# A change to a kernel

A Trainium2 kernel in Tile for eight cores. Each change is traced through the code before it is run; then its result is given, and at the end why.

## The reference

~~~python
import numpy as np
import jax
import jax.numpy as jnp
def _softmax(x, axis=-1):
    return jax.nn.softmax(x, axis=axis)
def _gelu(x):
    return jax.nn.gelu(x, approximate=True)
def _silu(x):
    return jax.nn.silu(x)
def _sigmoid(x):
    return jax.nn.sigmoid(x)
def _layernorm(x, axis=-1, eps=1e-05):
    m = jnp.mean(x, axis=axis, keepdims=True)
    v = jnp.var(x, axis=axis, keepdims=True)
    return (x - m) / jnp.sqrt(v + eps)
def _scatter_add(tgt, idx, src, axis=0):
    return tgt.at[idx].add(src)
def _segment_sum(src, seg, n):
    return jax.ops.segment_sum(src, seg, n)
kernel_name = 'mk_prb_d1_jaxref_r4_e9536c'
def setup_float32(seed: int=0):
    np.random.seed(seed)
    _w = jnp.asarray
    def _L0_attn_setup():
        import jax, jax.numpy as jnp
        import numpy as np
        D_MODEL = 256
        N_HEADS = 16
        D_HEAD = D_MODEL // N_HEADS
        B, T = (2, 512)
        EPS = 1e-05
        key = jax.random.key(0)
        ks = jax.random.split(key, 5)
        s = 1.0 / np.sqrt(D_MODEL)
        return {'x': jax.random.normal(ks[0], (B, T, D_MODEL), dtype=jnp.float32), 'W_q': jax.random.normal(ks[1], (D_MODEL, D_MODEL), dtype=jnp.float32) * s, 'W_k': jax.random.normal(ks[2], (D_MODEL, D_MODEL), dtype=jnp.float32) * s, 'W_v': jax.random.normal(ks[3], (D_MODEL, D_MODEL), dtype=jnp.float32) * s, 'W_o': jax.random.normal(ks[4], (D_MODEL, D_MODEL), dtype=jnp.float32) * s, 'gn_weight': jnp.ones((D_MODEL,), dtype=jnp.float32), 'gn_bias': jnp.zeros((D_MODEL,), dtype=jnp.float32)}
    _L0_attn_in = _L0_attn_setup()
    def _L0_ffn_setup():
        import jax, jax.numpy as jnp
        import numpy as np
        D, H, O, E, TOPK = (256, 1024, 256, 8, 2)
        B, L = (2, 512)
        ROUTE_SCALE = 1.0
        key = jax.random.key(0)
        ks = jax.random.split(key, 7)
        gb = float(np.sqrt(6.0 / (E + D)))
        return {'x': jax.random.normal(ks[0], (B, L, D), dtype=jnp.float32), 'gate_w': jax.random.uniform(ks[1], (E, D), jnp.float32, -gb, gb), 'gate_b': jnp.zeros((E,), jnp.float32), 'w1': jax.random.normal(ks[2], (E, D, H), jnp.float32) * 0.02, 'b1': jnp.zeros((E, H), jnp.float32), 'w2': jax.random.normal(ks[3], (E, H, O), jnp.float32) * 0.02, 'b2': jnp.zeros((E, O), jnp.float32)}
    _L0_ffn_in = _L0_ffn_setup()
    _d = {'L0_attn_x': _L0_attn_in['x'], 'L0_attn_W_q': _L0_attn_in['W_q'], 'L0_attn_W_k': _L0_attn_in['W_k'], 'L0_attn_W_v': _L0_attn_in['W_v'], 'L0_attn_W_o': _L0_attn_in['W_o'], 'L0_attn_gn_weight': _L0_attn_in['gn_weight'], 'L0_attn_gn_bias': _L0_attn_in['gn_bias'], 'L0_ffn_gate_w': _L0_ffn_in['gate_w'], 'L0_ffn_gate_b': _L0_ffn_in['gate_b'], 'L0_ffn_w1': _L0_ffn_in['w1'], 'L0_ffn_b1': _L0_ffn_in['b1'], 'L0_ffn_w2': _L0_ffn_in['w2'], 'L0_ffn_b2': _L0_ffn_in['b2']}
    _x0 = _d['L0_attn_x']
    _d['L0_attn_x'] = jax.random.normal(jax.random.fold_in(jax.random.key(0), 1), (4, 1024, 256), dtype=_x0.dtype)
    del _x0
    return _d
def reference_float32(L0_attn_x, L0_attn_W_q, L0_attn_W_k, L0_attn_W_v, L0_attn_W_o, L0_attn_gn_weight, L0_attn_gn_bias, L0_ffn_gate_w, L0_ffn_gate_b, L0_ffn_w1, L0_ffn_b1, L0_ffn_w2, L0_ffn_b2):
    def _L0_attn_ref(x, W_q, W_k, W_v, W_o, gn_weight, gn_bias):
        import jax, jax.numpy as jnp
        import numpy as np
        D_MODEL = 256
        N_HEADS = 16
        D_HEAD = D_MODEL // N_HEADS
        B, T = (2, 512)
        EPS = 1e-05
        b, t, dm = x.shape
        h, dh = (N_HEADS, D_HEAD)
        gammas = 1.0 - 2.0 ** (-5.0 - jnp.arange(h, dtype=jnp.float32))
        q = (x @ W_q.T).reshape(b, t, h, dh)
        k = (x @ W_k.T).reshape(b, t, h, dh)
        v = (x @ W_v.T).reshape(b, t, h, dh)
        idx = jnp.arange(t)
        diff = idx[:, None] - idx[None, :]
        pow_ = jnp.maximum(diff, 0).astype(jnp.float32)
        decay = jnp.where(diff >= 0, gammas[:, None, None] ** pow_, 0.0)
        scale = jnp.sqrt(jnp.float32(dh))
        attn = jnp.einsum('bihd,bjhd->bhij', q, k) * decay[None] / scale
        y = jnp.einsum('bhij,bjhd->bihd', attn, v)
        mean = y.mean(axis=(1, 3), keepdims=True)
        var = y.var(axis=(1, 3), keepdims=True)
        yn = (y - mean) / jnp.sqrt(var + EPS)
        yn = yn.reshape(b, t, dm) * gn_weight + gn_bias
        return yn @ W_o.T
    def _L0_ffn_ref(x, gate_w, gate_b, w1, b1, w2, b2):
        import jax, jax.numpy as jnp
        import numpy as np
        D, H, O, E, TOPK = (256, 1024, 256, 8, 2)
        B, L = (2, 512)
        ROUTE_SCALE = 1.0
        Bb, Ll, Dd = x.shape
        N = Bb * Ll
        x_flat = x.reshape(N, Dd)
        logits = x_flat @ gate_w.T + gate_b
        probs = jax.nn.softmax(logits * ROUTE_SCALE, axis=-1)
        topk_vals, topk_idx = jax.lax.top_k(probs, TOPK)
        dense_gate = jnp.zeros((N, E), probs.dtype).at[jnp.arange(N)[:, None], topk_idx].set(topk_vals)
        h = jax.nn.relu(jnp.einsum('nd,edh->neh', x_flat, w1) + b1)
        y = jnp.einsum('neh,eho->neo', h, w2) + b2
        out_flat = jnp.einsum('ne,neo->no', dense_gate, y)
        return out_flat.reshape(Bb, Ll, O)
    x = L0_attn_x
    xn = _layernorm(x, axis=-1)
    x = x + _L0_attn_ref(xn, L0_attn_W_q, L0_attn_W_k, L0_attn_W_v, L0_attn_W_o, L0_attn_gn_weight, L0_attn_gn_bias) + _L0_ffn_ref(xn, L0_ffn_gate_w, L0_ffn_gate_b, L0_ffn_w1, L0_ffn_b1, L0_ffn_w2, L0_ffn_b2)
    return x
_drawn_inputs = setup_float32
def setup_float32(seed=0):
    import zlib
    import numpy as np
    out = dict(_drawn_inputs(seed))
    spreads = {'L0_attn_gn_weight': (1.0, 0.2),
     'L0_attn_gn_bias': (0.0, 0.1),
     'L0_ffn_gate_b': (0.0, 0.721),
     'L0_ffn_b1': (0.0, 0.474),
     'L0_ffn_b2': (0.0, 0.1)}
    factors = {}
    for name, (base, spread) in spreads.items():
        noise = np.random.default_rng([zlib.crc32(name.encode()), seed]).standard_normal(out[name].shape)
        drawn = base * np.exp(spread * noise) if base else spread * noise
        out[name] = jnp.asarray(drawn.astype(out[name].dtype))
    for name, factor in factors.items():
        out[name] = (out[name] * factor).astype(out[name].dtype)
    return out
def setup_inputs():
    return {k: jnp.asarray(v).astype(jnp.bfloat16) for k, v in setup_float32(0).items()}
def reference(**inputs):
    out = reference_float32(**{k: v.astype(jnp.float32) for k, v in inputs.items()})
    return jax.tree.map(lambda v: v.astype(jnp.bfloat16), out)
~~~

## The kernel

This version passes the check below. Lines that stand in the diff are not repeated here, as marked.

~~~python
import math
from contextlib import ExitStack
import ml_dtypes
import numpy as np
from concourse import bass, mybir
from concourse.libnrt import PhysicalAddress, logical_to_physical_core_id, get_dma_mask_from_physical
BF = mybir.dt.bfloat16
F32 = mybir.dt.float32
OP = mybir.AluOpType
ACTF = mybir.ActivationFunctionType
ET = mybir.EngineType
EPS = 1e-5
NE, H = 8, 1024
def input_shard_spec():
    return {"L0_attn_x": (("core_a", "core_b"), "hbm", None)}
def _tables():
    h = np.arange(16)
    lng = np.log(1.0 - 2.0 ** (-5.0 - h.astype(np.float64)))
    p = np.arange(128)
    f = {}
    hp = np.stack([p // 16, 8 + p // 16], 1)
    f["lng"] = lng[hp]
    f["nlng"] = -lng[hp]
    tok = (np.arange(4)[None, :] * 128 + p[:, None]).astype(np.float64)
    f["dktok"] = np.exp(-tok[:, :, None] * lng[None, None, :]).reshape(128, 64)
    f["par"] = np.stack([(p // 16) % 2 == 0, (p // 16) % 2 == 1], 1).astype(np.float64)
    bd = (p[:, None] // 16 == p[None, :] // 16).astype(np.float64)
    f["bd"] = bd
    f["sid"] = (np.arange(8)[None, :] * 128 + p[:, None]).astype(np.float64)
    f["bd32"] = bd / 32.0
    f["bdg"] = np.concatenate([bd * np.exp(512 * lng[hp[:, g]])[:, None] for g in range(2)], 1)
    off, cols, n = {}, [], 0
    for k, v in f.items():
        off[k] = (n, n + v.shape[1])
        n += v.shape[1]
        cols.append(v)
    fp = np.concatenate(cols, 1).astype(np.float32)
    b = {}
# ... lines 39 to 45 stand in the diff
        n += v.shape[1]
        bcols.append(v)
    return fp, off, np.concatenate(bcols, 1).astype(ml_dtypes.bfloat16), boff
def kernel(tc, ins, outs):
    nc = tc.nc
    ctx = ExitStack()
    with ctx:
        _body(ctx, tc, nc, ins, outs[0])
def _peer(arm, r):
    k = logical_to_physical_core_id(arm.logical - arm.logical % 8 + r, arm.node_id_4)
    pa = PhysicalAddress.from_phys(k, node_id=arm.node_id_4)
    return pa, get_dma_mask_from_physical(arm.pa.phys, pa.phys)
def _body(ctx, tc, nc, ins, out):
    fp, fo, bp, bo = _tables()
    cp = ctx.enter_context(tc.sbuf_pool(name="const", bufs=1))
    wk = ctx.enter_context(tc.sbuf_pool(name="work", bufs=3))
# ... lines 62 to 68 stand in the diff
    stin = cp.tile([128, 4], F32, name="stin")
    st = cp.tile([128, 4], F32, name="st")
    gat = cp.tile([128, 4, 8, 256], BF, name="gat")
    ot = cp.tile([128, 4, 256], BF, name="ot")
    cc = ctx.enter_context(tc.collective(
        replica_groups=[list(range(8))], sems=6, shared_outs=[sin[:], stin[:], gat[:]]))
    ctx.enter_context(tc.manual_schedule(engines={ET.PE, ET.Activation, ET.DVE, ET.Pool, ET.SP}))
    fdr = nc.inline_tensor(fp, name="ftab")
    bdr = nc.inline_tensor(bp, name="btab")
    xs = cp.tile([128, 4, 256], BF, name="xs")
    xd = ins["L0_attn_x"][0].rearrange("(t p) d -> p t d", p=128)
    for i in range(2):
        nc.sync.dma_start(out=xs[:, 2 * i:2 * i + 2], in_=xd[:, 2 * i:2 * i + 2])
    cb = cp.tile([128, bp.shape[1]], BF, name="cb")
    nc.scalar.dma_start(out=cb[:], in_=bdr[:, :])
    vg = cp.tile([16, 128], BF, name="vg")
    nc.scalar.dma_start(out=vg[:], in_=ins["L0_ffn_gate_w"][:, :].rearrange("e (c p) -> (e c) p", p=128))
    wn = cp.tile([128, 4, 2, 256], BF, name="wn")
    gb = cp.tile([128, 8], BF, name="gb")
    cf = cp.tile([128, fp.shape[1]], F32, name="cf")
    def loadw(en, i):
        k = "L0_attn_W_" + "qkvo"[i]
# ... lines 91 to 99 stand in the diff
    ident = B("ident")
    vn = cp.tile([128, 128], BF, name="vn")
    nc.vector.memzero(vn[:])
    it = cp.tile([128, 512], F32, name="it")
# ... lines 104 to 109 stand in the diff
    for k, r0 in [("L0_attn_gn_weight", 96), ("L0_attn_gn_bias", 98)]:
        nc.gpsimd.dma_start(out=vn[r0:r0 + 2, :], in_=ins[k][:].rearrange("(c p) -> c p", p=128))
    nc.gpsimd.iota(iota8[:], pattern=[[1, 8]], base=0, channel_multiplier=0, allow_small_or_imprecise_dtypes=True)
    nc.gpsimd.iota(io2[:], pattern=[[2, 1024]], base=0, channel_multiplier=0, allow_small_or_imprecise_dtypes=True)
    w1 = cp.tile([128, NE, 2, H], BF, name="w1")
    w2 = cp.tile([128, NE, 8, 256], BF, name="w2")
    for e in range(NE):
        nc.sync.dma_start(out=w1[:, e], in_=ins["L0_ffn_w1"][e].rearrange("(k p) h -> p k h", p=128))
        nc.sync.dma_start(out=w2[:, e], in_=ins["L0_ffn_w2"][e].rearrange("(c p) o -> p c o", p=128))
    ones = cp.tile([128, 128], BF, name="ones")
    nc.vector.memset(ones[:], 1.0)
    eps = cp.tile([128, 1], F32, name="eps")
    nc.vector.memset(eps[:], EPS)
    M = cp.tile([128, 6, 8], BF, name="M")
    nc.vector.memzero(M[:])
    ge = cp.tile([128, 8, 9], F32, name="ge")
    nc.vector.memzero(ge[:])
    vp = cp.tile([128, 4, 8, 3, 16], BF, name="vp")
    nc.gpsimd.memzero(vp[:])
    nc.gpsimd.memzero(zsend[:])
    xg = cp.tile([128, 2, 1536], BF, name="xg")
    nc.gpsimd.memzero(xg[:, :, 1024:1536])
    yg = cp.tile([128, 2, 1536], BF, name="yg")
    nc.gpsimd.memzero(yg[:, :, 0:512])
    yes = []
    for i in range(2):
        yes.append(cp.tile([128, 2, 512], BF, name="ye%d" % i))
# ... lines 137 to 144 stand in the diff
    bs = cp.tile([128, 4, 6], F32, name="bs")
    mv = cp.tile([128, 4, 2], F32, name="mv")
    rstd = cp.tile([128, 4], F32, name="rstd")
    xn = cp.tile([128, 4, 256], BF, name="xn")
    xT = cp.tile([128, 2, 512], BF, name="xT")
    xnT = cp.tile([128, 2, 512], BF, name="xnT")
    dq = cp.tile([128, 2, 512], F32, name="dq")
    dk = cp.tile([128, 2, 512], F32, name="dk")
    wT = cp.tile([128, 4, 2, 256], BF, name="wT")
    A_, V_ = nc.scalar.copy, nc.vector.tensor_copy
    def turn(src, dst, i, cpy):
        pt = bank("ptx", "b", (128, 2, 256), BF)
        for k in range(2):
            for t in range(2):
                nc.tensor.transpose(pt[:, k, t * 128:(t + 1) * 128], src[:, 2 * i + t, k * 128:(k + 1) * 128], ident)
        cpy(out=dst[:, :, i * 256:(i + 1) * 256], in_=pt[:])
    def turnw(i, tag):
        pt = bank("pt", tag, (128, 2, 256), BF)
        for m in range(2):
            for k in range(2):
                nc.tensor.transpose(pt[:, k, m * 128:(m + 1) * 128], wn[:, i, m, k * 128:(k + 1) * 128], ident)
        A_(out=wT[:, i], in_=pt[:])
    for t in range(4):
        nc.vector.bn_stats(out=bs[:, t], in_=xs[:, t])
    for t in range(4):
        nc.vector.bn_aggr(out=mv[:, t], in_=bs[:, t])
    pvg = bank("pvg", "s0", (128, 16), BF)
    turn(xs, xT, 0, A_)
    nc.tensor.transpose(pvg[:], vg[:], ident[0:16, 0:16])
    gwT = cp.tile([128, 8, 2], BF, name="gwT")
    A_(out=gwT[:], in_=pvg[:].rearrange("p (e k) -> p e k", k=2))
    turn(xs, xT, 1, V_)
    nc.scalar.activation(out=rstd[:], in_=mv[:, :, 1], func=ACTF.Ln, bias=eps[:])
    nc.scalar.activation(out=rstd[:], in_=rstd[:], func=ACTF.Exp, scale=-0.5)
    gw = gwT[:].rearrange("p e k -> p k e")
    pl = bank("pl", "y", (128, 5, 8))
    for k in range(2):
        nc.tensor.matmul(pl[:, 4], lhsT=ones[:], rhs=gw[:, k], start=k == 0, stop=k == 1)
# ... lines 183 to 195 stand in the diff
    lg = cp.tile([128, 4, 8], F32, name="lg")
    lm = cp.tile([128, 4, 8], F32, name="lm")
    G = cp.tile([128, 8], F32, name="G")
# ... lines 199 to 206 stand in the diff
    for t in range(4):
        nc.vector.max(out=m8[:, t], in_=lg[:, t])
    for t in range(4):
        nc.vector.max_index(out=i8[:, t], in_max=m8[:, t], in_values=lg[:, t])
    i8f = cp.tile([128, 8], F32, name="i8f")
    nc.vector.tensor_tensor(out=i8f[:, 0:8:2], in0=i8[:, :, 0], in1=i8[:, :, 1], op=OP.min)
    nc.vector.tensor_tensor(out=i8f[:, 1:8:2], in0=i8[:, :, 0], in1=i8[:, :, 1], op=OP.max)
    oh = cp.tile([128, 8, 8], F32, name="oh")
    gt = cp.tile([128, 8, 8], F32, name="gt")
    io_b = iota8[:].unsqueeze(1).to_broadcast([128, 8, 8])
    i8_b = i8f[:].unsqueeze(2).to_broadcast([128, 8, 8])
    nc.vector.tensor_tensor(out=oh[:], in0=io_b, in1=i8_b, op=OP.is_equal)
    Mp = cp.tile([128, 4, 8], BF, name="Mp")
# ... lines 220 to 233 stand in the diff
    tid = cp.tile([128, 8], F32, name="tid")
    prs = cp.tile([128, 8, 10], F32, name="prs")
    gm = cp.tile([128, 8, 8], F32, name="gm")
    gs = cp.tile([128, 8], F32, name="gs")
    PT = cp.tile([128, 8, 512], BF, name="PT")
    def gates():
        nc.vector.tensor_sub(out=ex[:], in0=lg[:], in1=bc(m8[:, :, 0]))
        nc.scalar.activation(out=ex[:], in_=ex[:], func=ACTF.Exp)
        nc.vector.reduce_sum(out=sm[:], in_=ex[:], axis=mybir.AxisListType.X)
        nc.vector.reciprocal(out=sm[:], in_=sm[:])
        V_(out=rt[:, :, 0:2], in_=B("tokp").rearrange("p (t s) -> p t s", s=2))
        nc.vector.tensor_mul(out=rt[:, :, 2:10], in0=ex[:], in1=bc(sm[:]))
        nc.vector.tensor_tensor(out=ge[:, :, 0:8], in0=F("sid").unsqueeze(2).to_broadcast([128, 8, 8]),
                                in1=pps[:, 0].unsqueeze(1).to_broadcast([128, 8, 8]), op=OP.is_ge)
    def slots():
        pr = bank("pr", "y", (128, 8, 10))
        for b in range(8):
            for t in range(4):
                nc.tensor.matmul(pr[:, b], lhsT=P[:, t, b * 128:(b + 1) * 128], rhs=rt[:, t], start=t == 0, stop=t == 3,
                                 skip_group_check=True)
        V_(out=prs[:], in_=pr[:])
        nc.vector.tensor_add(out=tid[:], in0=prs[:, :, 0], in1=prs[:, :, 1])
        nc.vector.tensor_sub(out=gm[:], in0=ge[:, :, 0:8], in1=ge[:, :, 1:9])
# ... lines 257 to 263 stand in the diff
    kd = cp.tile([128, 2, 512], BF, name="kd")
    kt = cp.tile([128, 4, 256], BF, name="kt")
    def proj(i, g, name):
        pq = bank(name, "b")
        for k in range(2):
            nc.tensor.matmul(pq[:], lhsT=wT[:, i, k, g * 128:(g + 1) * 128], rhs=xnT[:, k], start=k == 0, stop=k == 1)
        return pq
    def qproj(g):
        pq = proj(0, g, "pq")
        nc.vector.scalar_tensor_tensor(out=qd[:, g], in0=pq[:], scalar=0.25, in1=dq[:, g], op0=OP.mult, op1=OP.mult)
        for par in range(2):
            (nc.gpsimd if g else nc.vector).tensor_scalar(
                out=qp[:, g, :, par], in0=qd[:, g].rearrange("p (c i) -> p c i", c=4),
                scalar1=F("par")[:, par:par + 1], scalar2=None, op0=OP.mult)
    def kproj(g):
        pk = proj(1, g, "pk")
# ... lines 280 to 286 stand in the diff
        pkv = pkvs[t]
        nc.vector.tensor_mul(out=kt[:, t].rearrange("p (h d) -> p h d", h=16),
# ... lines 289 to 296 stand in the diff
    sd = cp.tile([128, 2, 4], F32, name="sd")
    slm = cp.tile([128, 4, 2, 8], F32, name="slm")
    nc.vector.tensor_mul(out=slm[:], in0=oh[:].rearrange("p (t s) e -> p t s e", s=2),
                         in1=pps[:, 1:5].unsqueeze(2).to_broadcast([128, 4, 2, 8]))
    nc.vector.reduce_sum(out=sl[:], in_=slm[:].rearrange("p t s e -> p (t s) e"), axis=mybir.AxisListType.X)
    nc.vector.scalar_tensor_tensor(out=sd[:, 0], in0=sl[:, 0:8:2], scalar=-1.0, in1=sl[:, 1:8:2], op0=OP.mult, op1=OP.subtract)
    nc.vector.tensor_sub(out=sd[:, 1], in0=sl[:, 1:8:2], in1=sl[:, 0:8:2])
    pgs = [bank("pg%d" % i, "s%d" % i) for i in range(4)]
    P = cp.tile([128, 4, 1024], BF, name="P")
    yT = cp.tile([128, 2, 512], BF, name="yT")
    P2 = yT[:].rearrange("p a b -> p (a b)")
    ad = cp.tile([128, 3, 1024], F16, name="ad")
    regs = cp.tile([1, 8, 2], mybir.dt.int32, name="regs")
    for t in range(3):
        nc.scalar.activation(out=ad[:, t], in_=io2[:], func=ACTF.Abs, bias=sd[:, 0, t:t + 1])
    nc.vector.tensor_scalar(out=P[:, 3], in0=io2[:], scalar1=0.5, scalar2=sl[:, 6:7], op0=OP.mult, op1=OP.is_equal)
    nc.vector.tensor_scalar(out=P2, in0=io2[:], scalar1=0.5, scalar2=sl[:, 7:8], op0=OP.mult, op1=OP.is_equal)
    V_(out=regs[:, :, 0], in_=pps[0:1, 0])
    nc.vector.tensor_scalar(out=regs[:, :, 1], in0=pps[0:1, 5], scalar1=1.0, scalar2=None, op0=OP.max)
    nc.vector.tensor_add(out=P[:, 3], in0=P[:, 3], in1=P2)
    for n_, t in enumerate((3, 0, 1, 2)):
        if t < 3:
            nc.vector.tensor_scalar(out=P[:, t], in0=ad[:, t], scalar1=sd[:, 1, t:t + 1], scalar2=None, op0=OP.is_equal)
            if t:
                kvout(t - 1)
        for i in range(4):
            nc.tensor.matmul(pgs[i][:], lhsT=xn[:, t, i % 2 * 128:(i % 2 + 1) * 128],
# ... lines 324 to 341 stand in the diff
                                 rhs=vp[:, j, 4 * g:4 * g + 4, 0:3:2, :], start=j == 0, stop=j == c)
        if c < 3:
# ... lines 344 to 357 stand in the diff
        srs[e] = {}
        for et, en in engs.items():
            n = en.value_load(regs[0:1, e, 1:2], min_val=1, max_val=512)
            srs[e][et] = en.shape_register(e)
            en.move_shape([srs[e][et]], [[(1, n)]])
        if e:
            offs[e] = nc.gpsimd.value_load(regs[0:1, e, 0:1], min_val=0, max_val=1024)
            xes[e] = wk.tile([128, 2, 512], BF, name="xe", tag="xe", bufs=3)
# ... lines 366 to 419 stand in the diff
    def score(g, h):
        tl = [bank("psc%d" % r, "s%d" % r, (128, 2, 2, 128)) for r in range(4)]
        for cc_ in range(2):
            c = 2 * h + cc_
            for r in range(4):
                nc.tensor.matmul(tl[r][:, cc_], lhsT=kd[32 * r:32 * r + 32, g, c * 128:(c + 1) * 128],
                                 rhs=qp[32 * r:32 * r + 32, g, c], start=True, stop=True)
        def out_(r):
            A = wk.tile([128, 2, 2, 128], BF, name="A", tag="A%d" % r, bufs=1)
            if r % 2:
                nc.vector.tensor_mul(out=A[:].rearrange("p a b c -> p (a b) c"), in0=tl[r][:].rearrange("p a b c -> p (a b) c"),
                                     in1=B("caus").unsqueeze(1).to_broadcast([128, 4, 128]))
            else:
                A_(out=A[:], in_=tl[r][:])
                nc.gpsimd.affine_select(out=A[:].rearrange("p a b c -> p (a b) c"), in_=A[:].rearrange("p a b c -> p (a b) c"),
                                        pattern=[[0, 4], [1, 128]], compare_op=OP.is_ge, fill=0.0, base=0,
                                        channel_multiplier=-1)
            As[g, h, r] = A
        return [lambda r=r: out_(r) for r in (1, 0, 3, 2)]
    def attend(g, h):
        if h == 0:
            py = pys[g] = bank("py", "y")
            nc.tensor.matmul(py[:], lhsT=sin[:, g], rhs=qd[:, g], start=True, stop=False, skip_group_check=True)
            for c in range(1, 4):
                nc.tensor.matmul(py[:, c * 128:(c + 1) * 128], lhsT=S[:, c - 1, g], rhs=qd[:, g, c * 128:(c + 1) * 128],
                                 start=False, stop=False, skip_group_check=True)
        py = pys[g]
        for cc_ in range(2):
            c = 2 * h + cc_
            for par in range(2):
                for r in (1, 3, 0, 2):
                    nc.tensor.matmul(py[32 * r:32 * r + 32, c * 128:(c + 1) * 128],
                                     lhsT=vp[:, c, 4 * g + r].rearrange("p s d -> p (s d)")[:, par * 16:par * 16 + 32],
                                     rhs=As[g, h, r][:, cc_, par], start=False, stop=h == 1 and cc_ == 1 and par == 1, skip_group_check=True)
    def inter(g):
        py = pys[g]
        A_(out=yT[:, g], in_=py[:])
        nc.vector.bn_stats(out=ybs[:, g], in_=py[:])
        nc.vector.bn_aggr(out=ysb[:, g], in_=ybs[:, g])
        V_(out=st[:, 2 * g:2 * g + 1], in_=ysb[:, g, 0:1])
        nc.vector.scalar_tensor_tensor(out=st[:, 2 * g + 1:2 * g + 2], in0=ysb[:, g, 0:1], scalar=ysb[:, g, 0:1],
# ... lines 461 to 505 stand in the diff
        me = arm.logical % 8
# ... lines 507 to 517 stand in the diff
    b_ = cp.tile([128, 2], F32, name="b_")
    yn = cp.tile([128, 2, 512], BF, name="yn")
    nc.vector.tensor_add(out=st2[:], in0=st[:], in1=stin[:])
    pst = bank("pst", "y", (128, 4))
    nc.tensor.matmul(pst[:], lhsT=F("bd32"), rhs=st2[:], start=True, stop=True)
    V_(out=hs[:], in_=pst[:].rearrange("p (g s) -> p g s", g=2))
    nc.vector.tensor_mul(out=a_[:], in0=hs[:, :, 0], in1=hs[:, :, 0])
# ... lines 525 to 550 stand in the diff
        for j in range(2):
            for m in range(2):
                nc.tensor.transpose(pt[:, j, m * 128:(m + 1) * 128], yg[:, m, (b + j) * 128:(b + j + 1) * 128], ident)
        (A_ if b % 4 else V_)(out=ys[:, b:b + 2], in_=pt[:])
    for t in range(4):
        for b in range(8):
            nc.tensor.matmul(pos[t][:], lhsT=PT[:, b, t * 128:(t + 1) * 128], rhs=ys[:, b], start=False, stop=b == 7)
        nc.vector.tensor_add(out=ot[:, t], in0=pos[t][:], in1=xs[:, t])
    of = out[:, :, :].flatten_outer_dims().rearrange("(r t p) o -> p t r o", t=4, p=128)
    for arm in tc.SwitchCoreId([ET.Pool, ET.SP], n=128):
        me = arm.logical % 8
        if me:
            pa, mask = _peer(arm, 0)
            for t in range(4):
                cc.remote_dma(gat[:, t, me], ot[:, t], remote_sem=cc.sems[2 + t], pid=pa.pnc, routing_id=pa.rid,
                              dma_engine_mask=mask)
        else:
            for t in range(4):
                nc.sync.dma_start(out=of[:, t, 0], in_=ot[:, t])
                inc = 0
                for r in range(1, 8):
                    k = logical_to_physical_core_id(arm.logical + r, arm.node_id_4)
                    inc += bin(get_dma_mask_from_physical(k, arm.pa.phys)).count("1")
                cc.wait_inc(cc.sems[2 + t], inc, acquire=[gat[:, t]])
                nc.sync.dma_start(out=of[:, t, 1:8], in_=gat[:, t, 1:8])
~~~

## The check

Each version is built for the chip and then run in the instruction-level simulator with its race detector on. The run must end, and the outputs must be finite and agree with the reference within bounds. A version can fail by a data race, a semaphore race, a deadlock, NaN or inf, wrong values, a read of memory that it has not written, or a refusal by the build. The simulator fills memory that was never written with NaN and refuses most reads of bytes that still belong to an earlier tile. Tile gives a tile its slot at its first write; tiles of one tag take their slots in the order in which the code first writes them, while other ready work may be reordered; a deadlock over slots is found when the kernel is built.

## Change 1, to the kernel above

~~~diff
--- before.py
+++ after.py
@@ -39,7 +39,7 @@
     b["ident"] = np.eye(128)
     b["caus"] = (p[:, None] <= p[None, :]).astype(np.float64)
     b["tri"] = (p[:, None] < p[None, :]).astype(np.float64)
-    b["tokp"] = np.stack([np.stack([np.full(128, 128.0 * t), p], 1) for t in range(4)], 1).reshape(128, 8)
+    b["tokp"] = 2 * np.stack([np.stack([np.full(128, 128.0 * t), p], 1) for t in range(4)], 1).reshape(128, 8)
     boff, bcols, n = {}, [], 0
     for k, v in b.items():
         boff[k] = (n, n + v.shape[1])
@@ -62,7 +62,7 @@
     ps = ctx.enter_context(tc.psum_pool(name="ps", bufs=1))
     F16 = mybir.dt.float16
     def bank(name, tag, shape=(128, 512), dt=F32):
-        return ps.tile(list(shape), dt, name=name, tag=tag, bufs=3 if tag == "b" else 1)
+        return ps.tile(list(shape), dt, name=name, tag=tag, bufs=2 if tag == "b" else 1)
     sin = cp.tile([128, 2, 128], BF, name="sin")
     ssend = cp.tile([128, 2, 128], BF, name="ssend")
     zsend = cp.tile([128, 2, 128], BF, name="zsend")
@@ -91,9 +91,8 @@
         en.dma_start(out=wn[:, i], in_=ins[k][:, :].rearrange("(m p) d -> p m d", p=128))
     loadw(nc.sync, 1)
     loadw(nc.sync, 2)
-    nc.scalar.dma_start(out=gb[:], in_=ins["L0_ffn_gate_b"][:].unsqueeze(0).to_broadcast([128, 8]))
-    loadw(nc.scalar, 0)
     nc.scalar.preload_act_table_set("natural_log_exp_and_others")
+    loadw(nc.sync, 0)
     nc.sync.dma_start(out=cf[:], in_=fdr[:, :])
     B = lambda k: cb[:, bo[k][0]:bo[k][1]]
     F = lambda k: cf[:, fo[k][0]:fo[k][1]]
@@ -104,6 +103,7 @@
     iota8 = cp.tile([128, 8], F32, name="iota8")
     io2 = cp.tile([128, 1024], F16, name="io2")
     nc.gpsimd.iota(it[:], pattern=[[1, 512]], base=0, channel_multiplier=0, allow_small_or_imprecise_dtypes=True)
+    nc.gpsimd.dma_start(out=gb[:], in_=ins["L0_ffn_gate_b"][:].unsqueeze(0).to_broadcast([128, 8]))
     loadw(nc.gpsimd, 3)
     for k, r0, nr in [("L0_ffn_b1", 0, 64), ("L0_ffn_b2", 64, 16)]:
         nc.gpsimd.dma_start(out=vn[r0:r0 + nr, :], in_=ins[k][:, :].rearrange("e (c p) -> (e c) p", p=128))
@@ -137,8 +137,8 @@
         nc.gpsimd.memzero(yes[i][:])
     wz = cp.tile([128, 512], BF, name="wz")
     nc.vector.memzero(wz[:])
-    def warm(n):
-        pw = bank("warm", "y")
+    def warm(n, tag="y"):
+        pw = bank("warm", tag)
         for _ in range(n):
             nc.tensor.matmul(pw[:], lhsT=wz[:, 0:128], rhs=wz[:], start=True, stop=True, skip_group_check=True)
     warm(6)
@@ -183,13 +183,12 @@
     for t in range(4):
         for k in range(2):
             nc.tensor.matmul(pl[:, t], lhsT=xT[:, k, t * 128:(t + 1) * 128], rhs=gw[:, k], start=k == 0, stop=k == 1)
-    for t in range(4):
+    def norm(t):
         nc.vector.tensor_scalar(out=xn[:, t], in0=xs[:, t], scalar1=mv[:, t, 0:1], scalar2=rstd[:, t:t + 1],
                                 op0=OP.subtract, op1=OP.mult)
+    norm(0)
     turnw(1, "s1")
     turnw(2, "s2")
-    for i in range(2):
-        turn(xn, xnT, i, A_)
     def decay(g):
         nc.scalar.activation(out=dq[:, g], in_=it[:], func=ACTF.Exp, scale=F("lng")[:, g:g + 1])
         nc.scalar.activation(out=dk[:, g], in_=it[:], func=ACTF.Exp, scale=F("nlng")[:, g:g + 1])
@@ -199,8 +198,13 @@
     bc = lambda ap: ap.unsqueeze(2).to_broadcast([128, 4, 8])
     V_(out=G[:], in_=pl[:, 4])
     nc.vector.tensor_mul(out=lm[:], in0=G[:].unsqueeze(1).to_broadcast([128, 4, 8]), in1=bc(mv[:, :, 0]))
+    norm(1)
     nc.vector.tensor_sub(out=lg[:], in0=pl[:, 0:4], in1=lm[:])
+    turn(xn, xnT, 0, A_)
+    norm(2)
     nc.vector.tensor_mul(out=lg[:], in0=lg[:], in1=bc(rstd[:]))
+    norm(3)
+    turn(xn, xnT, 1, A_)
     nc.vector.tensor_add(out=lg[:], in0=lg[:], in1=gb[:].unsqueeze(1).to_broadcast([128, 4, 8]))
     m8 = cp.tile([128, 4, 8], F32, name="m8")
     i8 = cp.tile([128, 4, 8], mybir.dt.uint16, name="i8")
@@ -220,14 +224,6 @@
     nc.vector.tensor_add(out=M[:, 1:5], in0=oh[:, 0:8:2], in1=oh[:, 1:8:2])
     nc.vector.tensor_tensor(out=gt[:], in0=io_b, in1=i8_b, op=OP.is_gt)
     nc.vector.tensor_add(out=Mp[:], in0=gt[:, 0:8:2], in1=gt[:, 1:8:2])
-    pp = bank("pp", "y", (128, 6, 8))
-    nc.tensor.matmul(pp[:], lhsT=B("tri"), rhs=M[:], start=True, stop=False, skip_group_check=True)
-    for t in range(4):
-        nc.tensor.matmul(pp[:, t + 2:6], lhsT=ones[:], rhs=M[:, t + 1:t + 2].to_broadcast([128, 4 - t, 8]),
-                         start=False, stop=False, skip_group_check=True)
-    for t in range(4):
-        nc.tensor.matmul(pp[:, 0:5], lhsT=ones[:], rhs=Mp[:, t:t + 1].to_broadcast([128, 5, 8]),
-                         start=False, stop=t == 3, skip_group_check=True)
     ex = cp.tile([128, 4, 8], F32, name="ex")
     sm = cp.tile([128, 4], F32, name="sm")
     rt = cp.tile([128, 4, 10], BF, name="rt")
@@ -257,7 +253,7 @@
         nc.vector.tensor_mul(out=gm[:], in0=gm[:], in1=prs[:, :, 2:10])
         nc.vector.reduce_sum(out=gs[:], in_=gm[:], axis=mybir.AxisListType.X)
     def ptab(b):
-        nc.vector.tensor_scalar(out=PT[:, b], in0=it[:], scalar1=tid[:, b:b + 1], scalar2=gs[:, b:b + 1],
+        nc.vector.tensor_scalar(out=PT[:, b], in0=io2[:, 0:512], scalar1=tid[:, b:b + 1], scalar2=gs[:, b:b + 1],
                                 op0=OP.is_equal, op1=OP.mult)
     qd = cp.tile([128, 2, 512], BF, name="qd")
     qp = cp.tile([128, 2, 4, 2, 128], BF, name="qp")
@@ -280,7 +276,7 @@
         nc.vector.tensor_mul(out=kd[:, g], in0=pk[:], in1=dk[:, g])
     pkvs = {}
     def kvproj(t):
-        pkv = pkvs[t] = bank("pkv", "b", (128, 2, 256))
+        pkv = pkvs[t] = bank("pkv", pkv_tags.get(t, "d"), (128, 2, 256))
         for k in range(2):
             nc.tensor.matmul(pkv[:], lhsT=xnT[:, k, t * 128:(t + 1) * 128], rhs=wT[:, 1:3, k, :], start=k == 0, stop=k == 1)
     def kvout(t):
@@ -289,8 +285,22 @@
                              in0=pkv[:, 0].rearrange("p (h d) -> p h d", h=16),
                              in1=F("dktok")[:, t * 16:(t + 1) * 16].unsqueeze(2).to_broadcast([128, 16, 16]))
         A_(out=vp[:, t, :, 0:3:2, :], in_=pkv[:, 1].rearrange("p (r q d) -> p r q d", q=2, d=16))
+    pkv_tags = {0: "b", 1: "b", 2: "d"}
     for t in range(3):
         kvproj(t)
+    turnw(0, "s0")
+    turnw(3, "s1")
+    decay(0)
+    warm(2)
+    pp = bank("pp", "y", (128, 6, 8))
+    nc.tensor.matmul(pp[:], lhsT=B("tri"), rhs=M[:], start=True, stop=False, skip_group_check=True)
+    for t in range(4):
+        nc.tensor.matmul(pp[:, t + 2:6], lhsT=ones[:], rhs=M[:, t + 1:t + 2].to_broadcast([128, 4 - t, 8]),
+                         start=False, stop=False, skip_group_check=True)
+    for t in range(4):
+        nc.tensor.matmul(pp[:, 0:5], lhsT=ones[:], rhs=Mp[:, t:t + 1].to_broadcast([128, 5, 8]),
+                         start=False, stop=t == 3, skip_group_check=True)
+    warm(5, "s3")
     pps = cp.tile([128, 6, 8], F32, name="pps")
     V_(out=pps[:], in_=pp[:])
     sl = cp.tile([128, 8], F32, name="sl")
@@ -324,18 +334,13 @@
                              rhs=P[:, t, i // 2 * 512:(i // 2 + 1) * 512], start=n_ == 0, stop=n_ == 3)
     for i in range(4):
         (V_ if i % 2 else A_)(out=xg[:, i % 2, i // 2 * 512:(i // 2 + 1) * 512], in_=pgs[i][:])
-    kvproj(3)
-    kvout(2)
-    kvout(3)
     pv = bank("pv", "y", (128, 128), BF)
     nc.tensor.transpose(pv[:], vn[:], ident)
     vT = cp.tile([128, 128], F32, name="vT")
     A_(out=vT[:], in_=pv[:])
-    turnw(0, "s0")
-    turnw(3, "s1")
     S = cp.tile([128, 3, 2, 128], BF, name="S")
     def state(c):
-        pu = bank("pu", "b", (128, 2, 128))
+        pu = bank("pu", "d", (128, 2, 128))
         for g in range(2):
             for j in range(c + 1):
                 nc.tensor.matmul(pu[:, g], lhsT=kt[:, j, g * 128:(g + 1) * 128],
@@ -344,14 +349,6 @@
             nc.vector.tensor_mul(out=S[:, c], in0=pu[:], in1=F("bd").unsqueeze(1).to_broadcast([128, 2, 128]))
         else:
             nc.vector.tensor_mul(out=ssend[:], in0=pu[:], in1=F("bdg").rearrange("p (g n) -> p g n", g=2))
-    state(3)
-    decay(0)
-    for arm in tc.SwitchCoreId([ET.Pool], n=128):
-        me = arm.logical % 8
-        pa, mask = _peer(arm, me ^ 1)
-        cc.remote_dma(sin[:], (ssend if me % 2 == 0 else zsend)[:], remote_sem=cc.sems[0],
-                      pid=pa.pnc, routing_id=pa.rid, dma_engine_mask=mask)
-        cc.wait_inc(cc.sems[0], bin(mask).count("1"), acquire=[sin[:]])
     engs = {ET.PE: nc.tensor, ET.Activation: nc.scalar, ET.DVE: nc.vector}
     hTs, srs, offs, xes = {}, {}, {}, {}
     def stage(e):
@@ -366,54 +363,61 @@
             nc.gpsimd.tensor_copy(out=xes[e][:], in_=xg[:, :, bass.ds(offs[e], 512)])
         else:
             xes[e] = xg
-    def up(e, cs, extra=()):
-        extra = list(extra)
+    def unit(e, c):
         sr, xe = srs[e], xes[e]
         if e not in hTs:
             hTs[e] = wk.tile([128, 8, 512], BF, name="hT", tag="hT", bufs=2)
         hT = hTs[e]
+        ph = bank("ph", "b" if e < 6 else ("b", "b", "s0", "s1", "b", "b", "s2", "s3")[c])
+        for k in range(2):
+            nc.tensor.matmul(ph[:].shape_from_register(sr[ET.PE]), lhsT=w1[:, e, k, c * 128:(c + 1) * 128],
+                             rhs=xe[:, k, 0:512].shape_from_register(sr[ET.PE]),
+                             start=k == 0, stop=k == 1)
+        bias = vT[:, e * 8 + c:e * 8 + c + 1]
+        if c % 2 == 0:
+            s_ = sr[ET.Activation]
+            nc.scalar.activation(out=hT[:, c].shape_from_register(s_), in_=ph[:].shape_from_register(s_),
+                                 func=ACTF.Relu, bias=bias)
+        else:
+            s_ = sr[ET.DVE]
+            nc.vector.tensor_scalar(out=hT[:, c].shape_from_register(s_), in0=ph[:].shape_from_register(s_),
+                                    scalar1=bias, scalar2=0.0, op0=OP.add, op1=OP.max)
+    pyg = {}
+    def down(e, m, cs):
+        sr, hT = srs[e], hTs[e]
+        if m not in pyg:
+            pyg[m] = bank("pyg", "d" if e < 7 or m else "b")
+        py_ = pyg[m]
         for c in cs:
-            ph = bank("ph", "b")
-            for k in range(2):
-                nc.tensor.matmul(ph[:].shape_from_register(sr[ET.PE]), lhsT=w1[:, e, k, c * 128:(c + 1) * 128],
-                                 rhs=xe[:, k, 0:512].shape_from_register(sr[ET.PE]),
-                                 start=k == 0, stop=k == 1)
-            bias = vT[:, e * 8 + c:e * 8 + c + 1]
-            if c % 2 == 0:
-                s_ = sr[ET.Activation]
-                nc.scalar.activation(out=hT[:, c].shape_from_register(s_), in_=ph[:].shape_from_register(s_),
-                                     func=ACTF.Relu, bias=bias)
-            else:
-                s_ = sr[ET.DVE]
-                nc.vector.tensor_scalar(out=hT[:, c].shape_from_register(s_), in0=ph[:].shape_from_register(s_),
-                                        scalar1=bias, scalar2=0.0, op0=OP.add, op1=OP.max)
+            nc.tensor.matmul(py_[:].shape_from_register(sr[ET.PE]), lhsT=w2[:, e, c, m * 128:(m + 1) * 128],
+                             rhs=hT[:, c].shape_from_register(sr[ET.PE]), start=c == 0, stop=c == 7)
+        if 7 not in cs:
+            return
+        del pyg[m]
+        bias = vT[:, 64 + e * 2 + m:65 + e * 2 + m]
+        ye = yes[e % 2] if e else yg
+        s_ = sr[ET.DVE if m else ET.Activation]
+        dst, src = ye[:, m, 0:512].shape_from_register(s_), py_[:].shape_from_register(s_)
+        if m == 0:
+            nc.scalar.activation(out=dst, in_=src, func=ACTF.Identity, bias=bias)
+        else:
+            nc.vector.tensor_scalar(out=dst, in0=src, scalar1=bias, scalar2=None, op0=OP.add)
+            if e < 7:
+                put(e)
+        if e == 7:
+            V_(out=yg[:, m, bass.ds(off7, 512)], in_=ye[:, m])
+    def both(e, extra=()):
+        extra = list(extra)
+        for c in range(8):
+            unit(e, c)
             if extra:
                 extra.pop(0)()
+            down(e - 1, c // 4, range(c % 4 * 2, c % 4 * 2 + 2))
         for f in extra:
             f()
-    def down(e):
-        sr, hT = srs[e], hTs[e]
-        ye = yes[e % 2] if e else yg
-        for m in range(2):
-            py_ = bank("pyg", "b")
-            for c in range(8):
-                nc.tensor.matmul(py_[:].shape_from_register(sr[ET.PE]), lhsT=w2[:, e, c, m * 128:(m + 1) * 128],
-                                 rhs=hT[:, c].shape_from_register(sr[ET.PE]), start=c == 0, stop=c == 7)
-            bias = vT[:, 64 + e * 2 + m:65 + e * 2 + m]
-            if m == 0:
-                s_ = sr[ET.Activation]
-                nc.scalar.activation(out=ye[:, m, 0:512].shape_from_register(s_), in_=py_[:].shape_from_register(s_),
-                                     func=ACTF.Identity, bias=bias)
-            else:
-                s_ = sr[ET.DVE]
-                nc.vector.tensor_scalar(out=ye[:, m, 0:512].shape_from_register(s_), in0=py_[:].shape_from_register(s_),
-                                        scalar1=bias, scalar2=None, op0=OP.add)
     def put(e):
         if e:
             nc.gpsimd.tensor_copy(out=yg[:, :, bass.ds(offs[e], 512)], in_=yes[e % 2][:])
-    def put_last(e):
-        off = nc.vector.value_load(regs[0:1, e, 0:1], min_val=0, max_val=1024)
-        V_(out=yg[:, :, bass.ds(off, 512)], in_=yes[e % 2][:])
     ysb = cp.tile([128, 2, 2], F32, name="ysb")
     ybs = cp.tile([128, 2, 6], F32, name="ybs")
     pys, As = {}, {}
@@ -461,45 +465,43 @@
                                        in1=ysb[:, g, 1:2], op0=OP.mult, op1=OP.add)
     stage(0)
     stage(1)
-    up(0, range(0, 4))
-    qproj(0)
-    up(0, range(4, 8))
-    kproj(0)
+    for c in range(8):
+        unit(0, c)
+        if c == 1:
+            kvout(2)
+            kvproj(3)
+        if c == 3:
+            kvout(3)
     stage(2)
-    down(0)
+    state(3)
+    for arm in tc.SwitchCoreId([ET.Pool], n=128):
+        me = arm.logical % 8
+        pa, mask = _peer(arm, me ^ 1)
+        cc.remote_dma(sin[:], (ssend if me % 2 == 0 else zsend)[:], remote_sem=cc.sems[0],
+                      pid=pa.pnc, routing_id=pa.rid, dma_engine_mask=mask)
+        cc.wait_inc(cc.sems[0], bin(mask).count("1"), acquire=[sin[:]])
+    both(1, [lambda: qproj(0), lambda: kproj(0), gates])
+    slots()
     for c in range(3):
         state(c)
+    stage(3)
+    ev = score(0, 0)
     decay(1)
-    gates()
-    slots()
-    ev = score(0, 0)
-    up(1, range(0, 8), ev)
-    stage(3)
-    down(1)
-    put(1)
+    both(2, ev + [lambda: qproj(1), lambda: kproj(1)])
+    stage(4)
     attend(0, 0)
     ev = score(0, 1)
-    up(2, range(0, 4), ev)
-    qproj(1)
-    up(2, range(4, 8))
-    kproj(1)
-    stage(4)
-    down(2)
-    put(2)
+    both(3, ev)
+    stage(5)
     attend(0, 1)
     inter(0)
     ev = score(1, 0)
-    up(3, range(0, 8), ev)
-    stage(5)
-    down(3)
-    put(3)
+    both(4, ev + [lambda b=b: ptab(b) for b in (0, 1)])
+    stage(6)
     attend(1, 0)
     ev = score(1, 1)
-    up(4, range(8), ev)
-    stage(6)
-    ptab(0)
-    down(4)
-    put(4)
+    both(5, ev + [lambda b=b: ptab(b) for b in (2, 3)])
+    stage(7)
     attend(1, 1)
     inter(1)
     for arm in tc.SwitchCoreId([ET.Pool], n=128):
@@ -507,11 +509,11 @@
         pa, mask = _peer(arm, me ^ 1)
         cc.remote_dma(stin[:], st[:], remote_sem=cc.sems[1], pid=pa.pnc, routing_id=pa.rid, dma_engine_mask=mask)
         cc.wait_inc(cc.sems[1], bin(mask).count("1"), acquire=[stin[:]])
-    up(5, range(8), [lambda b=b: ptab(b) for b in (1, 2, 3)])
-    stage(7)
-    down(5)
-    put(5)
-    ptab(4)
+    both(6, [lambda b=b: ptab(b) for b in (4, 5, 6, 7)])
+    for c in range(5):
+        unit(7, c)
+        if c < 4:
+            down(6, 0, range(c * 2, c * 2 + 2))
     st2 = cp.tile([128, 4], F32, name="st2")
     hs = cp.tile([128, 2, 2], F32, name="hs")
     a_ = cp.tile([128, 2], F32, name="a_")
@@ -525,26 +527,23 @@
     nc.vector.tensor_sub(out=a_[:], in0=hs[:, :, 1], in1=a_[:])
     nc.scalar.activation(out=a_[:], in_=a_[:], func=ACTF.Ln, bias=eps[:])
     nc.scalar.activation(out=a_[:], in_=a_[:], func=ACTF.Exp, scale=-0.5)
-    up(6, range(4))
+    for c in range(5, 8):
+        unit(7, c)
+        down(6, 1, range(c * 2 - 10, c * 2 - 8))
+    down(6, 1, range(6, 8))
     nc.vector.tensor_mul(out=a_[:], in0=a_[:], in1=vT[:, 96:98])
     nc.vector.tensor_mul(out=b_[:], in0=hs[:, :, 0], in1=a_[:])
     nc.vector.tensor_sub(out=b_[:], in0=vT[:, 98:100], in1=b_[:])
     for g in range(2):
         nc.vector.tensor_scalar(out=yn[:, g], in0=yT[:, g], scalar1=a_[:, g:g + 1], scalar2=b_[:, g:g + 1],
                                 op0=OP.mult, op1=OP.add)
-    up(6, range(4, 8))
-    down(6)
-    put(6)
-    ptab(5)
-    ptab(6)
-    ptab(7)
     pos = [bank("pfin%d" % t, "s%d" % t, (128, 256)) for t in range(4)]
     for t in range(4):
         for g in range(2):
             nc.tensor.matmul(pos[t][:], lhsT=yn[:, g, t * 128:(t + 1) * 128], rhs=wT[:, 3, g], start=g == 0, stop=False)
-    up(7, range(8))
-    down(7)
-    put_last(7)
+    off7 = nc.vector.value_load(regs[0:1, 7, 0:1], min_val=0, max_val=1024)
+    for m in range(2):
+        down(7, m, range(8))
     ys = cp.tile([128, 8, 256], BF, name="ys")
     for b in range(0, 8, 2):
         pt = bank("pty", "b", (128, 2, 256), BF)
~~~

### Trace

1. Hunks in diff order.
- `tokp` doubled.
- Tag "b" goes from 3 slots to 2.
- W_q load moves to the sync queue, the `gb` load to the Pool queue.
- `warm` gains a tag.
- `norm(t)` replaces the loop; `turn(xn, ...)` is interleaved with the logits.
- `pp` and its matmuls move after `kvproj`.
- `ptab` compares with `io2[:, 0:512]`.
- `kvproj` and `state` use tag "d"; `turnw(0)`, `turnw(3)`, `decay(0)`, `warm(2)`, `warm(5, "s3")` move or appear early.
- `state(3)` and the `sin` exchange move after expert 0's units.
- `up`/`down` become `unit`/`down`/`both`, with "d", "b" and s0 to s3 banks.
- `put_last` becomes a copy per half at `off7`.
- The main sequence is rewritten; `ptab` calls become extras.

2. PSUM space: tags are b (2), d (1), y (1), s0 to s3 (4), eight in all. Largest tiles are `(128, 512)`, `(128, 2, 256)` and `(128, 2, 2, 128)` in F32, 2048 bytes, one bank. The Trainium skill's PSUM page gives eight 2 KiB banks per partition, so the sum is exactly full and legal.

3. Does doubling break the token match? `tokp` now holds 0, 256, 512, 768 and 0 to 254 in even steps; all fit bf16 exactly. `tid` is their sum, 2 × token. `io2` is `pattern=[[2, 1024]]`, so its first 512 entries are 0 to 1022, exact in F16. `op0=OP.is_equal` therefore hits column = token, and the only printed reader of `tokp` is `gates`. The scale agrees on both sides.

4. Loads. `gb`, `wn` and `cf` are allocated before the moved DMAs. `gb` is read by the last `tensor_add(out=lg...)`, tracked by Tile. It casts nothing and is a plain broadcast source, legal on the Pool queue. W_q on sync is read only by `turnw(0)`.

5. Is `xn` written before it is transposed? `turn(xn, xnT, 0, A_)` reads t = 0 and 1; `norm(0)` and `norm(1)` stand above it. `turn(xn, xnT, 1, A_)` reads 2 and 3, below `norm(2)` and `norm(3)`. `bc` is defined above its uses, and `lg` keeps its order: subtract, multiply by rstd, add gb. Nothing reads early.

6. Early slots, with each engine following code order. "y": `warm(6)`, `pl`, `warm(2)`, `pp`, `pv`. `pl`'s last readers are the G copy and `tensor_sub(out=lg[:]...)`, both above `warm(2)`. `pps` copies `pp` before `pv` is written. s0: `pvg`, then `turnw(0)`, then `pgs[0]`; s1: `turnw(1)`, `turnw(3)`, `pgs[1]`; each turn ends with its own `A_`. s3: `warm(5, "s3")` has no reader, then `pgs[3]`. No pair holds a slot against a later reader.

7. The "b" squeeze: `kvproj(0)` and `kvproj(1)` take both slots, and `kvproj(2)` takes d. Does a "b" write come before `kvout(0)`? Between them stand only turnw on s0/s1, y, s3 and `pgs`. `kvout(0)` runs at t=1 and `kvout(1)` at t=2 of the P loop. `unit(0, 0)` and `unit(0, 1)` come after, so both slots are free.

8. The "d" chain. `unit(0, 1)`, then `kvout(2)`, then `kvproj(3)`: the reader of pkv 2 stands before the write. `kvout(3)` at c == 3 empties it, then `state(3)` writes `pu` and its multiply drains to `ssend`. `both(1)` opens `pyg[0]` on d. First trip: `unit(1,0)`, `qproj(0)`, `down(0, 0, 0..1)`. At c=3 the range is 6, 7, so 7 is present, the bank is read and `del pyg[m]` runs. c=4 opens m=1, closed at c=7. States 0 to 2 follow with d free, then `both(2)`. Meanwhile "b" has unit and projection tiles, each drained inside its own call. The d tag never has two live tiles.

9. Is the moved projection data present? `qproj(0)` and `kproj(0)` need `wT[:, 0:2]` and `dq`, `dk` from `decay(0)`, all above. `decay(1)` stands above `both(2)`, whose extras run `qproj(1)` and `kproj(1)`. `score(1, 0)` comes after `both(3)`. `state(3)` needs kt and vp for 0 to 3, completed at `kvout(3)`.

10. Score banks: `score(0,0)` fills s0 to s3 and its four `out_` closures are drained in `both(2)` before `attend(0, 0)`. `score(0,1)` comes after that attend, so the bufs=1 `A%d` tiles have had their readers. The same order holds for g=1. On "y": `pr` is copied in `slots()` before `py`; `inter(0)` stands before `attend(1, 0)`; `inter(1)` before `pst`.

11. Late banks. `unit(6, 2)` takes s0 after `score(1,1)` was drained in `both(5)`. `unit(7, 2)`, 3, 6 and 7 reuse s0 to s3, each drained in the unit. `pfin` then holds them with no later s user. `down(7, 0)` uses b and `down(7, 1)` uses d, whose last tile, `down(6, 1)`, was closed by `range(6, 8)`. `pty` then uses b. For `down(6, 1)`: c=5,6,7 give 0–1, 2–3, 4–5, then 6–7: all eight once, start at 0 and stop at 7.

12. Accumulation: the unit group and the `pyg` group are open together. The PSUM page says a `first_mm` clears bits only in its own bank and quadrants; these are different banks, so interleaving keeps both sums.

13. SBUF rings. hT bufs 2: `unit(2, 0)` takes hT 0's slot, last read in `both(1)`; `unit(7, 0)` takes hT 5's, last read in `both(6)`. xe bufs 3: `stage(4)` takes xe 1's slot after `both(1)`; `stage(7)` takes xe 4's after `both(4)`. Does each unit find `srs[e]`? stage(2) precedes `both(2)`, stage(3) `both(3)`, up to stage(7) before `unit(7, 0)`.

14. Overlapping writes of `yg`: experts must land in order 0 to 7, as a later segment overwrites an earlier tail. `down(0)` writes 0:512, then Pool's `put(1)` to `put(6)`, with `put(6)` before the DVE copies at `off7`. Cross-engine order is a tracked WAW on `yg`. `off7` is assigned above the loop that calls `down(7, ...)`; max 1024 + 512 = 1536 fits. Tails of `yes[1]` past n are older finite values or the memzero, landing past slot 1023, which the transposes do not read.

15. Moved `sin` exchange: every Pool sends before its `wait_inc`, and `ssend` depends on nothing behind that wait. The same holds for `st` after `inter(1)`. No cross-core cycle appears. Sends, sems and counts are unchanged.

16. `gates` as third extra of `both(1)` precedes `slots()`; `ptab` 0 to 7 each appear once, after `slots()` and before `PT` is read. `gates` reads `pps`, written long before.

17. Weighing: no fault found. The riskiest new access is the "d" bank shared by kv, state and `pyg`, closed by `kvout(2)` before `kvproj(3)` and by `del pyg[m]` following the final read. Residual risk is tracking of the dynamic `yg` writes. The forecast is a pass.

Verdict before the run: it passes the check (chance of passing: 88 in 100).

### Result

The version passed the check.

## Why change 1 passed

A near version produced NaN or inf:

~~~text
concourse.bass_interp.WorkerFailure: Worker process crashed during simulation: 1 (exit code 1), 2 (exit code 1), 3 (exit code 1), 4 (exit code 1), 5 (exit code 1), 6 (exit code 1), 7 (exit code 1), 8 (exit code 1)
Worker 1 raised bass_rust.NonfiniteError: ptx_249 has 32768 nan elements, 50%
(The other workers' errors are in this exception's `raised`, and on stderr.)
~~~

From that version to this one:

~~~diff
--- before.py
+++ after.py
@@ -190,6 +190,4 @@
     turnw(1, "s1")
     turnw(2, "s2")
-    for i in range(2):
-        turn(xn, xnT, i, A_)
     def decay(g):
         nc.scalar.activation(out=dq[:, g], in_=it[:], func=ACTF.Exp, scale=F("lng")[:, g:g + 1])
@@ -203,7 +201,9 @@
     norm(1)
     nc.vector.tensor_sub(out=lg[:], in0=pl[:, 0:4], in1=lm[:])
+    turn(xn, xnT, 0, A_)
     norm(2)
     nc.vector.tensor_mul(out=lg[:], in0=lg[:], in1=bc(rstd[:]))
     norm(3)
+    turn(xn, xnT, 1, A_)
     nc.vector.tensor_add(out=lg[:], in0=lg[:], in1=gb[:].unsqueeze(1).to_broadcast([128, 4, 8]))
     m8 = cp.tile([128, 4, 8], F32, name="m8")
@@ -396,11 +396,7 @@
         del pyg[m]
         bias = vT[:, 64 + e * 2 + m:65 + e * 2 + m]
-        if e == 7:
-            off = (nc.vector if m else nc.scalar).value_load(regs[0:1, e, 0:1], min_val=0, max_val=1024)
-            dst, src = yg[:, m, bass.ds(off, 512)], py_[:]
-        else:
-            ye = yes[e % 2] if e else yg
-            s_ = sr[ET.DVE if m else ET.Activation]
-            dst, src = ye[:, m, 0:512].shape_from_register(s_), py_[:].shape_from_register(s_)
+        ye = yes[e % 2] if e else yg
+        s_ = sr[ET.DVE if m else ET.Activation]
+        dst, src = ye[:, m, 0:512].shape_from_register(s_), py_[:].shape_from_register(s_)
         if m == 0:
             nc.scalar.activation(out=dst, in_=src, func=ACTF.Identity, bias=bias)
@@ -409,4 +405,6 @@
             if e < 7:
                 put(e)
+        if e == 7:
+            V_(out=yg[:, m, bass.ds(off7, 512)], in_=ye[:, m])
     def both(e, extra=()):
         extra = list(extra)
@@ -544,4 +542,5 @@
         for g in range(2):
             nc.tensor.matmul(pos[t][:], lhsT=yn[:, g, t * 128:(t + 1) * 128], rhs=wT[:, 3, g], start=g == 0, stop=False)
+    off7 = nc.vector.value_load(regs[0:1, 7, 0:1], min_val=0, max_val=1024)
     for m in range(2):
         down(7, m, range(8))
~~~

The easiest place to break is the split of the layernorm. `def norm(t)` now writes one `xn[:, t]` per call, while `turn(xn, xnT, i, A_)` reads two: `src[:, 2 * i + t, ...]`. So `turn(xn, xnT, 0, A_)` needs t = 0 and 1, and `turn(xn, xnT, 1, A_)` needs t = 2 and 3. Here the first stands after `norm(0)` and `norm(1)`, the second after `norm(2)` and `norm(3)`.

The near version kept `for i in range(2): turn(xn, xnT, i, A_)` above `def decay(g)`, ahead of `norm(1)`. Its message fits exactly. The tile named `ptx` is (128, 2, 256), 65536 elements. With only t = 0 normalised, i = 0 transposes one unwritten 128-column block for each of two k: 128 × 2 × 128 = 32768, the 50% reported. For i = 1 both blocks would be unwritten, so the message is the first call's.

The rule: a read placed in program order ahead of the write has no earlier write to wait for, and the simulator fills unwritten memory with NaN; the latter comes from the check's description. On a chip the transposes would take whatever SBUF held (not run).

The trace in hindsight. One detail is false: step 17 puts `del pyg[m]` after the final read, and step 8 lists the two in that order, but in `down` the `del` stands after the last matmul and above the activation or `tensor_scalar` that reads the bank. It only drops the dictionary entry, and `py_` still names the tile, so the conclusion about "d" holds. Step 5 decided the case: it asked whether `xn` is written before it is transposed, listed t = 0 and 1, then 2 and 3, and found the `norm` calls above each `turn`. The opposite order is the very fault of the near version. Step 17 named the "d" bank as the riskiest access instead, which the near run did not reach.

The pass settles, in the simulator, the doubts about the "d" and "b" slots, the `off7` copies and the order of the dynamic `yg` writes. Step 14's claim about where the tail lands rests on the meaning of `regs` and on all assignments summing to 1024, which it did not derive.

To carry over. When a loop that fills a tile is split into single calls spread among other work, list for each reader the indices it touches and check that every one of those calls stands above it.
